# A change to a kernel

A Trainium2 kernel in raw Bass. Each change is traced through the code before it is run; then its result is given, and at the end why.

## The inputs

From the reference program:

~~~python
kernel_name = 'mk_metaformer_d1_conv_nchw256_r4_8d0fac'
~~~

The reference program's inputs, by name, type and shape:

~~~text
x: float32 [4, 64, 16, 16]
L0_conv_w_off: float32 [27, 64, 3, 3]
L0_conv_b_off: float32 [27]
L0_conv_w_dcn: float32 [64, 64, 3, 3]
L0_ffn_Wg: float32 [64, 8]
L0_ffn_bg: float32 [8]
L0_ffn_W1: float32 [8, 64, 256]
L0_ffn_b1: float32 [8, 256]
L0_ffn_W2: float32 [8, 256, 64]
L0_ffn_b2: float32 [8, 64]
~~~

## The kernel

This version passes the check below. Parts that the changes do not touch are left out, as marked.

~~~python
from contextlib import ExitStack
import concourse.bass as bass
from concourse import mybir
F32 = mybir.dt.float32
F32R = mybir.dt.float32r
I32 = mybir.dt.int32
U32 = mybir.dt.uint32
ACT = mybir.ActivationFunctionType
ALU = mybir.AluOpType
P = 128
NB, C, H, W = 4, 64, 16, 16
HW = H * W
NT = HW // P
KS = 3
TAPS = KS * KS
OM = 3 * TAPS
O = 64
E, HID = 8, 256
HC = HID // P
PAIRS = E // 2
ST = HW // P
RPT = P // W
HP, WP = H + 2, W + 2
GROUP = 3
UNITS = TAPS // GROUP
# ... lines 26 to 37 stand in the diff
             t1=(43, 47, 47, 51), stack=(54, 54, 54, 58), gate=(58, 59, 58, 62), logits=(60, 66, 60, 64),
             weights=(70, 71, 70, 76), spread0=(74, 74, 74, 81), spread1=(77, 78, 81, 83), xn=(-31, -33, -34, -33),
             fold=(110, 110, 114, 97))
ACT_AT = dict(hi=0, hats=(-11, -20, -20, -20), conv=(-26, -30, -30, -31), value=(-17, -23, -17, -19),
              half=(37, 39, 40, 40), stack=(54, 54, 54, 58), gate=(58, 56, 56, 61), tanh=(64, 66, 64, 70),
              weights=(69, 70, 70, 75), spread0=(73, 74, 74, 79), spread1=(77, 79, 78, 83), pad=(-42, -34, -35, -34))
DVE_AT = dict(lo=4, positions=(-18, -24, -24, -24), value=(-13, -19, -14, -15),
              product=(0, 0, 0, -12, -13, -14, -12, -13, -14, -12, -13, -14, -6, -7, -8, -6, -7, -8, -12, -13, -14,
                  -7, -14, -15, -13, -8, -9, -9, -3, -10, -7, -8, -9, -7, -8, -13), residual=(41, 41, 40, 41),
              stats=(46, 44, 44, 48), norm=(48, 51, 51, 55), top=(60, 64, 64, 68), gates=(64, 66, 66, 70),
# ... lines 48 to 61 stand in the diff
    return [b for b in range(first, NB) if BEATS * b + offsets[b] == beat]
def setup_due(beat, name):
    return [i for i in range(len(V_PIECES)) if SETUP_AT.get(f"{name}{i}") == beat]
def taps_due(beat, offset):
    slot, rest = divmod(beat - offset, TAP_BEATS)
    return [slot] if rest == 0 and 0 <= slot < SLOTS else []
def pieces_due(beat, offset):
    offsets = (offset,) * NB if isinstance(offset, int) else offset
    return [(b, piece) for b in range(1, NB) for piece in range(len(V_PIECES))
            if BEATS * b + offsets[b] + VALUE_STEP * piece == beat]
# ... lines 72 to 74 left out
def products_due(beat, offset):
    offsets = (offset,) * SLOTS if isinstance(offset, int) else offset
    return [slot for slot in range(GROUP, SLOTS) if TAP_BEATS * slot + offsets[slot] == beat]
def on_pool(u, j):
    return j in POOL_TILES[u]
def made(slot, pool):
    if slot < GROUP:
        return slot + 1
    if pool:
# ... lines 84 to 94 stand in the diff
    with ctx:
        def sb(name, shape, dt=F32):
            return ctx.enter_context(nc.sbuf_tensor(name, shape, dt))
        def ps(name):
            return ctx.enter_context(nc.psum_tensor(name, [P, 512], F32))
        def sem(name):
            return ctx.enter_context(nc.semaphore(name))
        xt = sb("xt", [P, NB * NT, C])
# ... lines 103 to 112 stand in the diff
        b2_col = sb("b2_col", [P, PAIRS])
        w2_sb = sb("w2_sb", [P, E, HC, O])
# ... lines 115 to 123 stand in the diff
        sel = sb("sel", [2 * E, PAIRS, 2 * O], F32R)
        grid = sb("grid", [P, W])
        eight = sb("eight", [P, E])
# ... lines 127 to 133 left out
        base = sb("base", [P, NT, OM])
# ... lines 135 to 139 left out
        xn1_hl = sb("xn1_hl", [P, NB * NT, 2 * C], F32R)
# ... lines 141 to 151 left out
        at = sb("at", [P, AT_RING, NT, GROUP, HW])
        a_hi = sb("a_hi", [P, A_RING, ST, HW], F32R)
        a_lo = sb("a_lo", [P, A_RING, ST, HW], F32R)
        v_hl = sb("v_hl", [P, NB, ST, TAPS, 2 * O], F32R)
        c1 = sb("c1", [O, 2, HW])
        c2 = sb("c2", [O, 2, HW])
        t1 = sb("t1", [O, NB, HW])
        st2 = sb("st2", [P, NT, 6])
# ... lines 160 to 170 stand in the diff
        topf = sb("topf", [P, NT, 2])
        diff = sb("diff", [P, NT])
        tanh_d = sb("tanh_d", [P, NT])
        pw = sb("pw", [P, NT, 2])
        onehot = sb("onehot", [P, NT, 2, E])
        gated = sb("gated", [P, NT, 2, E])
        wd = sb("wd", [P, NT, E])
# ... lines 178 to 184 stand in the diff
        bank_t = [ps("bank_t0"), ps("bank_t1")]
        bank_o = ps("bank_o")
        bank_p = ps("bank_p")
# ... lines 188 to 206 stand in the diff
        om_done, om_saved, omT, pos_ready, tanh_done, dist_ready, hats_ready, haty_ready = (
            sem(n) for n in ("om_done", "om_saved", "omT", "pos_ready", "tanh_done", "dist_ready", "hats_ready", "haty_ready"))
        v_done, v_hi, v_lo = sem("v_done"), sem("v_hi"), sem("v_lo")
        at_dve, at_pool = sem("at_dve"), sem("at_pool")
        tap_T, tap_hi, tap_lo, tap_mm = sem("tap_T"), sem("tap_hi"), sem("tap_lo"), sem("tap_mm")
        lo_half, t1_ready, t1T, var2, rstd2, xn2_ready, xn2T, x2s_ready = (
            sem(n) for n in ("lo_half", "t1_ready", "t1T", "var2", "rstd2", "xn2_ready", "xn2T", "x2s_ready"))
        lg_done, lg_saved, lgT, logit_ready, diff_ready, tanh_d_done, wd_ready, wdT, wt_ready, spread_done, spread_ready = (
            sem(n) for n in ("lg_done", "lg_saved", "lgT", "logit_ready", "diff_ready", "tanh_d_done", "wd_ready", "wdT", "wt_ready",
                             "spread_done", "spread_ready"))
        h_done, h_ready, y_done, tmp_ready, ya_ready, fold_done, fin_ready, stored = (
            sem(n) for n in ("h_done", "h_ready", "y_done", "tmp_ready", "ya_ready", "fold_done", "fin_ready", "stored"))
# ... lines 219 to 221 left out
        def _(sp):
            sp.dma_start(xt[:, 0:NT, :], x_tok[:, 0:NT, :]).then_inc(ld_xt0, 16)
            sp.dma_start(xt[:, NT:, :], x_tok[:, NT:, :]).then_inc(ld_xt1, 16)
# ... lines 225 to 244 stand in the diff
            sp.wait_ge(stored, 16 * NB)
        @block.gpsimd
        def _(pool):
            pool.memset(ident[:, :], 0.0).then_inc(pool_const, 1)
            pool.wait_ge(pool_const, 1)
            pool.affine_select(out=ident[:, :], in_=ident[:, :], compare_op=ALU.not_equal, fill=1.0, base=0,
                               pattern=[[-1, P]], channel_multiplier=1).then_inc(pool_const, 1)
            pool.memset(power[:, :], -0.5).then_inc(pool_const, 1)
            pool.iota(pidx[:, :], pattern=[[0, 1]], base=0, channel_multiplier=1).then_inc(pool_const, 1)
            pool.iota(grid[:, :], pattern=[[1, W]], base=0, channel_multiplier=0,
                      allow_small_or_imprecise_dtypes=True).then_inc(pool_const, 1)
            pool.iota(tapyx[:, 0:TAPS], pattern=[[1, KS], [0, KS]], base=-1, channel_multiplier=0,
                      allow_small_or_imprecise_dtypes=True).then_inc(pool_const, 1)
            pool.iota(tapyx[:, TAPS:], pattern=[[0, KS], [1, KS]], base=-1, channel_multiplier=0,
                      allow_small_or_imprecise_dtypes=True).then_inc(pool_const, 1)
            pool.memset(xpad[:, :, :, :].bitcast(F32), 0.0).then_inc(pool_const, 1)
            def rstd(var, src, dst, n, ready):
                pool.wait_ge(var, n)
                pool.wait_ge(pool_const, 3)
                pool.tensor_tensor(dst, src, power[:, 0:src.shape[1]], ALU.pow).then_inc(ready, 1)
            rstd(var1, ve1[:, 0:NT], rs1[:, 0:NT], 1, rstd1)
            pool.memset(sel_f[:, :, :, :], 0.0).then_inc(pool_chain, 1)
# ... lines 267 to 273 stand in the diff
            def product(u, taps=(0, GROUP)):
                b, g = divmod(u, UNITS)
                if b == 0:
# ... lines 277 to 281 left out
                if u >= AT_RING:
                    pool.wait_ge(tap_T, GROUP * (u - AT_RING + 1))
                k0, k1 = (g * GROUP + k for k in taps)
                shape = [P, k1 - k0, H, W]
                for j in range(NT):
                    if on_pool(u, j):
                        last = pool.tensor_tensor(
                            at[:, u % AT_RING, j, taps[0]:taps[1], :].rearrange("p k (y x) -> p k y x", x=W),
                            haty[:, b % 2, j, k0:k1, :].unsqueeze(3).broadcast_to(shape),
                            hats[:, b % 2, j, TAPS + k0:TAPS + k1, :].unsqueeze(2).broadcast_to(shape), ALU.mult)
                        last.then_inc(at_pool, 1)
            pool.wait_ge(pos_ready, 1)
            pool.tensor_tensor(dist[:, 1, :, :], pos[:, 0, 1, 0:2 * TAPS].unsqueeze(2).broadcast_to([P, 2 * TAPS, W]),
                               grid[:, :].unsqueeze(1).broadcast_to([P, 2 * TAPS, W]), ALU.subtract).then_inc(dist_ready, 1)
            pool.wait_ge(mask_ready, 1)
            pool.wait_ge(hats_ready, 1)
            pool.tensor_tensor(haty[:, 0, 1, :, :], hats[:, 0, 1, 0:TAPS, :],
                               mask[:, 0, 1, :].unsqueeze(2).broadcast_to([P, TAPS, H]), ALU.mult).then_inc(hats0_ready[1], 1)
            for k in range(GROUP):
                product(0, (k, k + 1))
            pool.iota(eight[:, :], pattern=[[1, E]], base=0, channel_multiplier=0,
                      allow_small_or_imprecise_dtypes=True).then_inc(eight_ready, 1)
            def distances(b):
                pool.wait_ge(pos_ready, b + 1)
                pool.wait_ge(hats_ready, b)
                pool.tensor_tensor(dist[:, :, :, :],
                                   pos[:, b % 2, :, 0:2 * TAPS].unsqueeze(3).broadcast_to([P, NT, 2 * TAPS, W]),
                                   grid[:, :].unsqueeze(1).unsqueeze(1).broadcast_to([P, NT, 2 * TAPS, W]),
                                   ALU.subtract).then_inc(dist_ready, 1)
            def masked_hats(b):
                pool.wait_ge(tanh_done, b + 1)
                pool.tensor_scalar(mask[:, b % 2, :, :], tanh_m[:, b % 2, :, :], 0.5, 0.5, ALU.mult, ALU.add).then_inc(mask_ready, 1)
                pool.wait_ge(mask_ready, b + 1)
                pool.wait_ge(hats_ready, b + 1)
                pool.tensor_tensor(haty[:, b % 2, :, :, :], hats[:, b % 2, :, 0:TAPS, :],
                                   mask[:, b % 2, :, :].unsqueeze(3).broadcast_to([P, NT, TAPS, H]), ALU.mult).then_inc(haty_ready, 1)
            for beat in range(LAST_BEAT + 1):
                for b in due(beat, POOL_AT["haty"], 1):
                    masked_hats(b)
                for b in due(beat, POOL_AT["dist"], 1):
# ... lines 322 to 332 stand in the diff
                    if 0 < j < PAIRS - (b == NB - 1):
                        pool.wait_ge(tmp_ready, PAIRS * b + j + 1)
                        if j > 1:
                            pool.wait_ge(ya_ready, (PAIRS - 1) * b + j - 1)
# ... lines 337 to 339 left out
                        pool.tensor_tensor(ya[:, j - 1, :], prev, tmp[:, j, :], ALU.add).then_inc(ya_ready, 1)
        @block.scalar
        def _(act):
            for half in range(2):
                act.dma_start(woff_raw[half * C:(half + 1) * C, :, :], w_off).then_inc(ld_woff, 16)
            act.wait_ge(pool_const, 3)
            act.activation(tanh_d[:, 0:1], power[:, 0:1], ACT.Gelu).then_inc(act_chain, 1)
            chain = [1]
            def chained(ins):
                chain[0] += 1
                ins.then_inc(act_chain, 1)
                act.wait_ge(act_chain, chain[0])
            def pad_image(b, bank, col):
                act.wait_ge(xn1T, b + 1)
                act.wait_ge(pool_const, CONSTS)
                act.activation(xpad[:, b, 1:1 + H, 1:1 + W],
                               bank[:, col:col + HW].rearrange("p (y x) -> p y x", x=W), ACT.Copy).then_inc(xpad_ready, 1)
                act.activation(xflat[:, b, :], bank[:, col:col + HW], ACT.Copy).then_inc(xflat_ready, 1)
            def save_offsets(b):
                act.wait_ge(om_done, b + 1)
                bank = bank_h[0] if b == 0 else bank_p
                act.activation(om_sb[:, b % 2, :], bank[0:2 * OM, 0:HW], ACT.Copy).then_inc(om_saved, 1)
            def hat_steps(b):
# ... lines 363 to 365 left out
                first = NT - 1 if b == 0 else 0
                chained(act.activation(adist[:, first:, :, :], dist[:, first:, :, :], ACT.Abs))
                act.activation(hats[:, b % 2, first:, :, :], adist[:, first:, :, :], ACT.Relu, bias=1.0, scale=-1.0).then_inc(hats_ready, 1)
            def value_hi(b, piece):
                st, k0, n = V_PIECES[piece]
                bank = V0_BANKS[piece] if b == 0 else bank_p
                act.wait_ge(v_done, len(V_PIECES) * b + piece + 1)
                act.activation(v_hl[:, b, st, k0:k0 + n, 0:O], bank[:, 0:n * O].rearrange("p (k o) -> p k o", o=O),
                               ACT.Copy).then_inc(v_hi, 1)
            act.wait_ge(ld_wdcn, 32)
            act.activation(wdcn_hi[:, :, :], wdcn_raw[:, :, :], ACT.Copy).then_inc(wdcn_hi_ready, 1)
            pad_image(0, bank_p, 0)
# ... lines 378 to 381 left out
            for beat in range(LAST_BEAT + 1):
                for slot in taps_due(beat, ACT_AT["hi"]):
                    act.wait_ge(tap_T, slot + 1)
                    if slot >= A_RING:
                        act.wait_ge(tap_mm, slot - A_RING + 1)
                    act.activation(a_hi[:, slot % A_RING, :, :].rearrange("p s t -> p (s t)"), t_bank(slot)[:, :],
# ... lines 388 to 397 stand in the diff
                for b in due(beat, ACT_AT["hats"], 1):
                    hat_steps(b)
                for b in due(beat, ACT_AT["tanh"]):
                    act.wait_ge(diff_ready, b + 1)
                    act.activation(tanh_d[:, :], diff[:, :], ACT.Tanh, scale=0.5).then_inc(tanh_d_done, 1)
                for b in due(beat, ACT_AT["half"]):
# ... lines 404 to 406 left out
                    act.activation(c1[:, b % 2, :], bank_o[O:2 * O, 0:HW], ACT.Copy).then_inc(lo_half, 1)
                for b in due(beat, ACT_AT["conv"], 1):
                    save_offsets(b)
                for b, piece in pieces_due(beat, ACT_AT["value"]):
                    value_hi(b, piece)
# ... lines 412 to 422 stand in the diff
                for half in range(2):
                    for b in due(beat, ACT_AT[f"spread{half}"]):
                        if b == NB - 1:
                            continue
                        act.wait_ge(spread_done, 2 * b + half + 1)
                        if b >= 2:
# ... lines 429 to 444 stand in the diff
            def chained(ins):
                chain[0] += 1
                ins.then_inc(dve_chain, 1)
                dve.wait_ge(dve_chain, chain[0])
            def norm_stats(tiles, ready):
                for t in tiles:
                    last = dve.bn_stats(st1[:, t, :], xt[:, t, :])
                chained(last)
                for t in tiles:
                    last = dve.bn_aggr(mv1[:, t, :], st1[:, t, :])
                chained(last)
                a, z = tiles[0], tiles[-1] + 1
                dve.tensor_scalar(ve1[:, a:z], mv1[:, a:z, 1], LN_C_EPS, None, ALU.add).then_inc(ready, 1)
            def norm_apply(tiles, n):
                dve.wait_ge(rstd1, n)
                for t in tiles:
                    last = dve.tensor_scalar(xn1[:, t, :], xt[:, t, :], mv1[:, t, 0:1], rs1[:, t:t + 1], ALU.subtract, ALU.mult)
                chained(last)
            def norm_split(tiles):
                a, z = tiles[0], tiles[-1] + 1
                chained(dve.tensor_copy(xn1_hl[:, a:z, 0:C], xn1[:, a:z, :]))
                dve.tensor_tensor(xn1_hl[:, a:z, C:], xn1[:, a:z, :], xn1_hl[:, a:z, 0:C].bitcast(F32),
                                  ALU.subtract).then_inc(xn1_ready, 1)
            def make_base():
                dve.wait_ge(pool_const, 7)
                dve.tensor_scalar(prow_i[:, :], pidx[:, :], W.bit_length() - 1, None, ALU.arith_shift_right)
                chained(dve.tensor_scalar(pcol_i[:, :], pidx[:, :], W - 1, None, ALU.bitwise_and))
                dve.tensor_copy(prow[:, :], prow_i[:, :])
                chained(dve.tensor_copy(pcol[:, :], pcol_i[:, :]))
                chained(dve.tensor_scalar(tapyx[:, 0:TAPS], tapyx[:, 0:TAPS], prow[:, 0:1], None, ALU.add))
# ... lines 475 to 480 left out
            def add_bias():
                dve.wait_ge(ld_boff, 16)
                dve.tensor_tensor(base[:, :, :], base[:, :, :], boff_bc[:, :].unsqueeze(1).broadcast_to([P, NT, OM]),
                                  ALU.add).then_inc(base_ready, 1)
            def positions(b):
# ... lines 486 to 488 left out
                dve.tensor_tensor(pos[:, b % 2, :, :], bank_p[:, 0:NT * 2 * OM].rearrange("p (j m) -> p j m", j=NT)[:, :, OM:],
                                  pos_a[:, :, :], ALU.add).then_inc(pos_ready, 1)
            def hats_0():
# ... lines 492 to 497 left out
                dve.tensor_scalar(mask[:, 0, :, :], tanh_m[:, 0, :, :], 0.5, 0.5, ALU.mult, ALU.add).then_inc(mask_ready, 1)
                dve.wait_ge(mask_ready, 1)
                dve.tensor_tensor(haty[:, 0, 0, :, :], hats[:, 0, 0, 0:TAPS, :],
                                  mask[:, 0, 0, :].unsqueeze(2).broadcast_to([P, TAPS, H]), ALU.mult).then_inc(hats0_ready[0], 1)
            def product(slot):
# ... lines 503 to 510 left out
                if u >= AT_RING:
                    dve.wait_ge(tap_T, GROUP * (u - AT_RING + 1))
                for j in range(NT):
                    if not on_pool(u, j):
                        dve.tensor_tensor(
                            at[:, u % AT_RING, j, slot % GROUP, :].rearrange("p (y x) -> p y x", x=W),
                            haty[:, b % 2, j, k, :].unsqueeze(2).broadcast_to([P, H, W]),
                            hats[:, b % 2, j, TAPS + k, :].unsqueeze(1).broadcast_to([P, H, W]), ALU.mult).then_inc(at_dve, 1)
            def value_lo(b, piece):
                st, k0, n = V_PIECES[piece]
                bank = V0_BANKS[piece] if b == 0 else bank_p
                dve.wait_ge(v_hi, len(V_PIECES) * b + piece + 1)
                dve.tensor_tensor(v_hl[:, b, st, k0:k0 + n, O:], bank[:, 0:n * O].rearrange("p (k o) -> p k o", o=O),
                                  v_hl[:, b, st, k0:k0 + n, 0:O].bitcast(F32), ALU.subtract).then_inc(v_lo, 1)
            def split(hi, lo, raw, ready):
                chained(dve.tensor_copy(hi, raw))
                dve.tensor_tensor(lo, raw, hi.bitcast(F32), ALU.subtract).then_inc(ready, 1)
            first, rest = list(range(NT)), list(range(NT, NB * NT))
            make_base()
            dve.wait_ge(ld_xt0, 16)
            norm_stats(first, var1)
            add_bias()
            norm_apply(first, 1)
            norm_split(first)
            dve.wait_ge(ld_woff, 32)
# ... lines 536 to 543 stand in the diff
            positions(0)
            dve.wait_ge(pos_ready, 1)
            hats_0()
            for slot in range(GROUP):
                product(slot)
            def finish(b):
                dve.wait_ge(fold_done, b + 1)
                dve.tensor_tensor(fin[:, b, :], bank_c[0:O, 0:HW], t1[:, b, :], ALU.add).then_inc(fin_ready, 1)
            for beat in range(LAST_BEAT + 1):
# ... lines 553 to 560 left out
                    product(slot)
                for slot in taps_due(beat, DVE_AT["lo"]):
                    dve.wait_ge(tap_hi, slot + 1)
# ... lines 564 to 574 stand in the diff
                    if b == 0:
                        dve.wait_ge(ld_xc, 16)
                    dve.wait_ge(lo_half, b + 1)
                    chained(dve.tensor_tensor(c2[:, b % 2, :], c1[:, b % 2, :], xc[:, b, :], ALU.add))
                    dve.tensor_tensor(t1[:, b, :], bank_o[0:O, 0:HW], c2[:, b % 2, :], ALU.add).then_inc(t1_ready, 1)
                for b in due(beat, DVE_AT["stats"]):
                    dve.wait_ge(t1T, b + 1)
                    for j in range(NT):
                        last = dve.bn_stats(st2[:, j, :], bank_c[:, j * O:(j + 1) * O])
                    chained(last)
                    for j in range(NT):
                        last = dve.bn_aggr(mv2[:, b % 2, j, :], st2[:, j, :])
                    chained(last)
# ... lines 588 to 608 stand in the diff
                    chained(last)
                    dve.tensor_tensor(diff[:, :], top[:, :, 0], top[:, :, 1], ALU.subtract).then_inc(diff_ready, 1)
                    for j in range(NT):
                        last = dve.max_index(topi[:, j, :], top[:, j, :], logit[:, j, :])
                    chained(last)
                    chained(dve.tensor_copy(topf[:, :, :], topi[:, :, 0:2]))
                    if b == 0:
                        dve.wait_ge(eight_ready, 1)
                    dve.tensor_tensor(onehot[:, :, :, :], eight[:, :].unsqueeze(1).unsqueeze(1).broadcast_to([P, NT, 2, E]),
                                      topf[:, :, :].unsqueeze(3).broadcast_to([P, NT, 2, E]), ALU.is_equal)
                for b in due(beat, DVE_AT["gates"]):
                    dve.wait_ge(tanh_d_done, b + 1)
                    dve.tensor_scalar(pw[:, :, 0], tanh_d[:, :], 0.5, 0.5, ALU.mult, ALU.add)
                    chained(dve.tensor_scalar(pw[:, :, 1], tanh_d[:, :], -0.5, 0.5, ALU.mult, ALU.add))
                    chained(dve.tensor_tensor(gated[:, :, :, :], onehot[:, :, :, :],
                                              pw[:, :, :].unsqueeze(3).broadcast_to([P, NT, 2, E]), ALU.mult))
                    chained(dve.tensor_tensor(wd[:, :, :], gated[:, :, 0, :], gated[:, :, 1, :], ALU.add))
                    split(wd_hl[:, :, 0:E], wd_hl[:, :, E:], wd[:, :, :], wd_ready)
                for half in range(2):
                    for b in due(beat, DVE_AT[f"spread{half}"], NB - 1):
                        dve.wait_ge(spread_done, 2 * b + half + 1)
                        dve.tensor_copy(spread[:, b % 2, 2 * half:2 * half + 2, :].rearrange("p j t -> p (j t)"),
                                        bank_c[:, :]).then_inc(spread_ready, 1)
                for b, j in second_products(beat):
                    dve.wait_ge(y_done, PAIRS * b + j + 1)
                    dve.wait_ge(spread_ready, 2 * b + j // 2 + 1)
                    if b > 0:
                        dve.wait_ge(ya_ready, (PAIRS - 1) * (b - 1) + max(j, 1))
                    dve.scalar_tensor_tensor(tmp[:, j, :], Y_BANKS[b][j][:, 0:HW], b2_col[:, j:j + 1], spread[:, b % 2, j, :],
                                             ALU.add, ALU.mult).then_inc(tmp_ready, 1)
# ... lines 639 to 643 left out
        def _(pe):
            released = {}
            def take(name, sem_, value):
                if name in released:
                    pe.wait_ge(*released[name])
                released[name] = (sem_, value)
# ... lines 650 to 654 left out
            def conv(b):
                bank = bank_h[0] if b == 0 else bank_p
# ... lines 657 to 670 left out
            def value(b, piece):
                st, k0, n = V_PIECES[piece]
                count = len(V_PIECES) * b + piece + 1
                if b == 0:
                    bank = V0_BANKS[piece]
                    released[("c", "y", "o", "h1")[piece]] = (v_lo, count)
                else:
                    bank = bank_p
                    take("p", v_lo, count)
                pe.wait_ge(wdcn_ready, 1)
                pe.wait_ge(xflat_ready, b + 1)
                src = xflat[:, b, st * P:(st + 1) * P]
                pe.matmul(bank[:, 0:n * O], src, wdcn_hi[:, k0:k0 + n, :], start=True, stop=False)
                pe.matmul(bank[:, 0:n * O], src, wdcn_lo[:, k0:k0 + n, :], start=False, stop=True).then_inc(v_done, 1)
            def keep_warm(n, bank):
                for _ in range(n):
                    pe.matmul(bank[:, 0:P], ident[:, :], ident[:, :], start=True, stop=True)
            pe.wait_ge(pool_const, 2)
            keep_warm(WARM, bank_y)
            released["p"] = (xflat_ready, 1)
            transpose_xn(0, bank_p, 0)
            pe.wait_ge(woff_ready, 1)
# ... lines 693 to 697 left out
            keep_warm(WARM_TAPS, bank_t[1])
            def sample(slot):
                b, k = divmod(slot, TAPS)
                pe.wait_ge(tap_lo, slot + 1)
# ... lines 702 to 705 left out
                for st in range(ST):
                    for part in (a_hi, a_lo):
                        last = pe.matmul(bank_o[:, 0:HW], v_hl[:, b, st, k, :], part[:, slot % A_RING, st, :],
# ... lines 709 to 744 stand in the diff
                pe.wait_ge(fold_ready, 1)
                last_b = b == NB - 1
                pe.wait_ge(ya_ready, (PAIRS - 1) * (b + 1) - last_b)
                last = pe.matmul(bank_c[0:O, 0:HW], fold[:, :], ya[:, PAIRS - 2 - last_b, :], start=True, stop=not last_b)
                if last_b:
                    pe.wait_ge(tmp_ready, PAIRS * NB)
                    last = pe.matmul(bank_c[0:O, 0:HW], fold[:, :], tmp[:, PAIRS - 1, :], start=False, stop=True)
                last.then_inc(fold_done, 1)
            for beat in range(LAST_BEAT + 1):
                for slot in taps_due(beat, PE_AT["tap"]):
                    pe.wait_ge(at_dve, made(slot, False))
                    pe.wait_ge(at_pool, made(slot, True))
                    last_tap = max((t for t in range(slot) if t_bank(t) is t_bank(slot)), default=None)
                    if last_tap is not None:
                        pe.wait_ge(tap_lo, last_tap + 1)
                    if slot == 3:
                        pe.wait_ge(v_lo, len(V_PIECES))
                    for st in range(ST):
                        for j in range(NT):
                            last = pe.transpose(t_bank(slot)[:, st * HW + j * P:st * HW + (j + 1) * P],
                                                at[:, slot // GROUP % AT_RING, j, slot % GROUP, st * P:(st + 1) * P], ident[:, :])
# ... lines 766 to 768 left out
                for b in due(beat, PE_AT["xn"], 1):
                    take("p", xflat_ready, b + 1)
                    transpose_xn(b, bank_p, 0)
# ... lines 772 to 778 left out
                for b in due(beat, PE_AT["t1"]):
                    take("c", xn2_ready, b + 1)
                    pe.wait_ge(t1_ready, b + 1)
                    for j in range(NT):
                        last = pe.transpose(bank_c[:, j * O:(j + 1) * O], t1[:, b, j * P:(j + 1) * P], ident[0:O, 0:O])
                    last.then_inc(t1T, 1)
                for b in due(beat, PE_AT["stack"]):
# ... lines 786 to 803 stand in the diff
                    pe.wait_ge(wd_ready, b + 1)
                    for j in range(NT):
                        last = pe.transpose(bank_c[0:2 * E, j * P:(j + 1) * P], wd_hl[:, j, :].bitcast(F32), ident[:, :])
                    last.then_inc(wdT, 1)
                for half in range(2):
                    for b in due(beat, PE_AT[f"spread{half}"]):
                        take("c", spread_ready, 2 * b + half + 1)
                        pe.wait_ge(wt_ready, b + 1)
                        pe.wait_ge(sel_ready, 1)
# ... lines 813 to 823 stand in the diff
            experts_out(PAIRS * NB - 1)
            fold_experts(NB - 1)
def kernel(**inputs):
    import numpy as np
    import concourse.bacc as bacc
    from concourse.bass_utils import run_bass_kernel_spmd
    x = np.asarray(inputs["x"])
    w_off = np.asarray(inputs["L0_conv_w_off"])
    b_off = np.asarray(inputs["L0_conv_b_off"])
    order = np.concatenate([np.arange(TAPS) * 2, np.arange(TAPS) * 2 + 1, np.arange(2 * TAPS, 3 * TAPS)])
    arrays = {
        "x_tok": x.reshape(NB, C, NT, P).transpose(3, 0, 2, 1).reshape(P, NB * NT, C),
        "x_ch": x.reshape(NB, C, HW).transpose(1, 0, 2),
        "w_off": w_off[order].reshape(OM, C, TAPS).transpose(1, 2, 0),
        "b_off": b_off[order],
# ... lines 839 to 848 stand in the diff
    args = [nc.dram_tensor(n, a.shape, mybir.dt.from_np(a.dtype), kind="ExternalInput").ap() for n, a in arrays.items()]
    out = nc.dram_tensor("out_0", (NB, C, HW), F32, kind="ExternalOutput").ap()
    metaformer_kernel(nc, *args, out)
    r = run_bass_kernel_spmd(nc, [arrays], core_ids=[0])
    return r.results[0]["out_0"].reshape(NB, C, H, W)
~~~

## The check

Each version is built for the chip and then run in the instruction-level simulator with its race detector on. The run must end, and the outputs must be finite and agree with the reference within bounds. A version can fail by a data race, a semaphore race, a deadlock, NaN or inf, wrong values, a read of memory that it has not written, or a refusal by the build. The simulator fills memory that was never written with NaN and refuses most reads of bytes that still belong to an earlier tile.

## Change 1, to the kernel above

~~~diff
--- before.py
+++ after.py
@@ -26,12 +26,12 @@
 SLOTS = NB * TAPS
 TAP_BEATS = 4
 BEATS = TAP_BEATS * TAPS
-W1_CHUNKS = 2
 V_PIECES = [(st, lo, n) for st in range(ST) for lo, n in ((0, 5), (5, 4))]
 LN_C_EPS, LN_T_EPS = 1e-6, 1e-5
-AT_RING, A_RING, H_RING = 4, 6, 4
+AT_RING, A_RING, H_RING = 4, 6, 3
 T_WIDE = 12
 LAG = 1
+HALF = E // 2
 WARM = 10
 WARM_TAPS = 8
 PE_AT = dict(tap=0, sample=8, conv=(-27, -32, -31, -32), om=(-23, -28, -27, -28), value=(-15, -21, -17, -17),
@@ -48,14 +48,13 @@
               xn=(-34, -36, -39, -36), fin=(111, 111, 111, 98), spread0=(75, 75, 75, 79), spread1=(79, 79, 79, 83))
 POOL_AT = dict(dist=(-19, -28, -28, -28), haty=(-12, -19, -19, -15), product=(3, 5, 3, 3, 3, 3, 3, 3, 3, 3, 3, -1),
                rstd=(42, 41, 40, 45))
-SETUP_AT = dict(w1_hi0=11, w1_hi1=29, w1_lo0=40, w1_lo1=41, sel=31, v0_0=3, v0_1=6, v0_2=1, v0_3=1)
+SETUP_AT = dict(sel=31, v0_0=3, v0_1=6, v0_2=1, v0_3=1)
 VALUE_STEP = 6
-FFN_AT = [[67, 74, 77, 83, 88, 93, 97, 105],
-          [69, 74, 77, 83, 88, 98, 100, 104],
-          [71, 74, 85, 89, 91, 92, 97, 106],
-          [74, 77, 80, 81, 82, 86, 89, 89]]
+FFN_AT = [[71, 80, 91, 101],
+          [72, 80, 93, 102],
+          [73, 87, 92, 100],
+          [74, 81, 84, 89]]
 POOL_TILES = [(1,), (0, 1), (1,), (0, 1), (0, 1), (1,), (0, 1), (0, 1), (0, 1), (0, 1), (0, 1), (0, 1)]
-W1_POOL = [True, False]
 LAST_BEAT = BEATS * (NB - 1) + FFN_AT[-1][-1]
 def due(beat, offset, first=0):
     offsets = (offset,) * NB if isinstance(offset, int) else offset
@@ -84,11 +83,11 @@
         return GROUP + sum(on_pool(u, j) for u in range(1, slot // GROUP + 1) for j in range(NT))
     return GROUP + sum(not on_pool(t // GROUP, j) for t in range(GROUP, slot + 1) for j in range(NT))
 def first_products(beat):
-    return [(b, e) for b in range(NB) for e in range(E) if BEATS * b + FFN_AT[b][e] == beat]
+    return [(b, j) for b in range(NB) for j in range(PAIRS) if BEATS * b + FFN_AT[b][j] == beat]
 def second_products(beat):
     def through(s):
-        first = sum(BEATS * b + FFN_AT[b][e] <= s for b in range(NB) for e in range(E))
-        return (first if s == LAST_BEAT else max(0, first - LAG)) // 2
+        first = sum(BEATS * b + FFN_AT[b][j] <= s for b in range(NB) for j in range(PAIRS))
+        return first if s == LAST_BEAT else max(0, first - LAG)
     return [divmod(n, PAIRS) for n in range(through(beat - 1), through(beat))]
 def metaformer_kernel(nc, x_tok, x_ch, w_off, b_off, w_dcn, wg, bg, w1, b1, w2, b2, out):
     ctx = ExitStack()
@@ -103,10 +102,8 @@
         xc = sb("xc", [C, NB, HW])
         woff_raw = sb("woff_raw", [P, TAPS, OM])
         wdcn_raw = sb("wdcn_raw", [P, TAPS, O])
-        w1_raw = sb("w1_raw", [P, E // 2, HID])
-        w1_half_hi = sb("w1_half_hi", [P, E // 2, HID], F32R)
-        w1_half_lo = sb("w1_half_lo", [P, E // 2, HID], F32R)
-        wg_raw = sb("wg_raw", [P, E])
+        w1_sb = sb("w1_sb", [P, HALF, HID])
+        wg_sb = sb("wg_sb", [C, E])
         boff_bc = sb("boff_bc", [P, OM])
         bg_bc = sb("bg_bc", [P, E])
         b1_col = sb("b1_col", [P, E * HC])
@@ -115,9 +112,6 @@
         woff = sb("woff", [P, TAPS, 2 * OM], F32R)
         wdcn_hi = sb("wdcn_hi", [P, TAPS, O], F32R)
         wdcn_lo = sb("wdcn_lo", [P, TAPS, O], F32R)
-        w1_hi = sb("w1_hi", [P, E, HID], F32R)
-        w1_lo = sb("w1_lo", [P, E, HID], F32R)
-        wg_hl = sb("wg_hl", [P, 2 * E], F32R)
         ident = sb("ident", [P, P])
         fold = sb("fold", [P, O])
         sel_f = sb("sel_f", [2 * E, PAIRS, 2, O])
@@ -160,11 +154,9 @@
         mv2 = sb("mv2", [P, 2, NT, 2])
         ve2 = sb("ve2", [P, 2, NT])
         rs2 = sb("rs2", [P, 2, NT])
-        xn2 = sb("xn2", [P, NT, C])
-        xn2_hl = sb("xn2_hl", [P, NT, 2 * C], F32R)
-        x2s = sb("x2s", [P, 2, HW], F32R)
-        lg_sb = sb("lg_sb", [2 * E, HW])
-        lg_a = sb("lg_a", [P, NT, E])
+        xn2 = sb("xn2", [P, NT, 2, C])
+        x2s = sb("x2s", [P, 2, HW])
+        lg_sb = sb("lg_sb", [E, HW])
         logit = sb("logit", [P, NT, E])
         top = sb("top", [P, NT, 8])
         topi = sb("topi", [P, NT, 8], U32)
@@ -178,7 +170,7 @@
         wd_hl = sb("wd_hl", [P, NT, 2 * E], F32R)
         wt = sb("wt", [2 * E, HW], F32R)
         spread = sb("spread", [P, 2, PAIRS, HW])
-        hid = sb("hid", [P, H_RING, HC, HW])
+        hid = sb("hid", [P, H_RING, 2, HC, HW])
         tmp = sb("tmp", [P, PAIRS, HW])
         ya = sb("ya", [P, 3, HW])
         fin = sb("fin", [O, NB, HW])
@@ -188,19 +180,19 @@
         bank_c = ps("bank_c")
         bank_h = [ps("bank_h0"), ps("bank_h1")]
         bank_y = ps("bank_y")
-        Y_BANKS = [[bank_y] * PAIRS] * (NB - 2) + [[bank_y, bank_p] * 2, [bank_y, bank_p, *bank_t]]
-        def h_bank(n):
-            return bank_h[n % 2] if n < E * (NB - 1) else [*bank_h, bank_o][n % 3]
+        Y_BANKS = [[bank_y] * PAIRS] * (NB - 2) + [[bank_y, bank_p] * 2] * 2
+        def h_banks(n):
+            return bank_t if n >= PAIRS * (NB - 2) and n % 2 else bank_h
         def t_bank(slot):
             return (bank_t + bank_h)[slot % 4] if slot < T_WIDE else bank_t[slot % 2]
         V0_BANKS = [bank_c, bank_y, bank_o, bank_h[1]]
         ld_xt0, ld_xt1, ld_xc, ld_woff, ld_wdcn = (sem(n) for n in ("ld_xt0", "ld_xt1", "ld_xc", "ld_woff", "ld_wdcn"))
         ld_w1, ld_w2, ld_wg, ld_boff, ld_bias = (sem(n) for n in ("ld_w1", "ld_w2", "ld_wg", "ld_boff", "ld_bias"))
         pool_const = sem("pool_const")
-        base_ready, woff_ready, wdcn_ready, wg_ready, w1_lo_ready, w1_copied, fold_ready, sel_ready, eight_ready = (
-            sem(n) for n in ("base_ready", "woff_ready", "wdcn_ready", "wg_ready", "w1_lo_ready", "w1_copied", "fold_ready", "sel_ready", "eight_ready"))
+        base_ready, woff_ready, wdcn_ready, fold_ready, sel_ready, eight_ready = (
+            sem(n) for n in ("base_ready", "woff_ready", "wdcn_ready", "fold_ready", "sel_ready", "eight_ready"))
         hats0_ready = [sem("hats0_ready0"), sem("hats0_ready1")]
-        wdcn_hi_ready, w1_hi_ready, mask_ready = sem("wdcn_hi_ready"), sem("w1_hi_ready"), sem("mask_ready")
+        wdcn_hi_ready, mask_ready = sem("wdcn_hi_ready"), sem("mask_ready")
         dve_chain, act_chain, pool_chain = sem("dve_chain"), sem("act_chain"), sem("pool_chain")
         var1, rstd1, xn1_ready, xn1T, xpad_ready, xflat_ready = (
             sem(n) for n in ("var1", "rstd1", "xn1_ready", "xn1T", "xpad_ready", "xflat_ready"))
@@ -225,20 +217,13 @@
             sp.dma_start(boff_bc[:, :], b_off.partition_broadcast(P)).then_inc(ld_boff, 16)
             for half in range(2):
                 sp.dma_start(wdcn_raw[half * C:(half + 1) * C, :, :], w_dcn).then_inc(ld_wdcn, 16)
-            for half in range(2):
-                sp.dma_start(wg_raw[half * C:(half + 1) * C, :], wg).then_inc(ld_wg, 16)
-            sp.dma_start(w1_raw[:, :, :], w1).then_inc(ld_w1, 16)
+            sp.dma_start(wg_sb[:, :], wg).then_inc(ld_wg, 16)
+            sp.dma_start(w1_sb[:, :, :], w1).then_inc(ld_w1, 16)
             sp.dma_start(xc[:, :, :], x_ch).then_inc(ld_xc, 16)
             sp.dma_start(bg_bc[:, :], bg.partition_broadcast(P)).then_inc(ld_bias, 16)
             sp.dma_start(b1_col[:, :], b1).then_inc(ld_bias, 16)
             sp.dma_start(b2_col[:, :], b2).then_inc(ld_bias, 16)
             sp.dma_start(w2_sb[:, :, :, :], w2).then_inc(ld_w2, 16)
-            for dst, part, ready in ((w1_hi, w1_half_hi, w1_hi_ready), (w1_lo, w1_half_lo, w1_lo_ready)):
-                sp.wait_ge(ready, W1_CHUNKS)
-                for half in range(2):
-                    for rows in range(2):
-                        sp.dma_start(dst[rows * C:(rows + 1) * C, half * E // 2:(half + 1) * E // 2, :].bitcast(F32),
-                                     part[half * C:(half + 1) * C, :, :].bitcast(F32)).then_inc(w1_copied, 16)
             for b in range(NB):
                 sp.wait_ge(fin_ready, b + 1)
                 sp.dma_start(out[b], fin[:, b, :]).then_inc(stored, 16)
@@ -267,7 +252,7 @@
             for i, row in enumerate((0, -E)):
                 pool.wait_ge(pool_chain, i + 1)
                 pool.affine_select(out=sel_f[:, :, :, :], in_=sel_f[:, :, :, :], compare_op=ALU.not_equal, fill=1.0,
-                                   base=row, pattern=[[-2, PAIRS], [-1, 2], [0, O]], channel_multiplier=1).then_inc(pool_chain, 1)
+                                   base=row, pattern=[[-1, PAIRS], [-HALF, 2], [0, O]], channel_multiplier=1).then_inc(pool_chain, 1)
             pool.wait_ge(wdcn_hi_ready, 1)
             pool.tensor_tensor(wdcn_lo[:, :, :], wdcn_raw[:, :, :], wdcn_hi[:, :, :].bitcast(F32), ALU.subtract).then_inc(wdcn_ready, 1)
             rstd(var1, ve1[:, NT:], rs1[:, NT:], 2, rstd1)
@@ -322,11 +307,6 @@
                     distances(b)
                 for u in units_due(beat, POOL_AT["product"]):
                     product(u)
-                for i in setup_due(beat, "w1_lo"):
-                    if W1_POOL[i]:
-                        pool.wait_ge(w1_hi_ready, i + 1)
-                        es = slice(i * E // 2 // W1_CHUNKS, (i + 1) * E // 2 // W1_CHUNKS)
-                        pool.tensor_tensor(w1_half_lo[:, es, :], w1_raw[:, es, :], w1_half_hi[:, es, :].bitcast(F32), ALU.subtract).then_inc(w1_lo_ready, 1)
                 for b in due(beat, POOL_AT["rstd"]):
                     rstd(var2, ve2[:, b % 2, :], rs2[:, b % 2, :], b + 1, rstd2)
                 for b, j in second_products(beat):
@@ -388,10 +368,6 @@
                                    ACT.Copy).then_inc(tap_hi, 1)
                 for b in due(beat, ACT_AT["pad"], 1):
                     pad_image(b, bank_p, 0)
-                for i in setup_due(beat, "w1_hi"):
-                    act.wait_ge(ld_w1, 16)
-                    es = slice(i * E // 2 // W1_CHUNKS, (i + 1) * E // 2 // W1_CHUNKS)
-                    act.activation(w1_half_hi[:, es, :], w1_raw[:, es, :], ACT.Copy).then_inc(w1_hi_ready, 1)
                 if beat == SETUP_AT["sel"]:
                     act.wait_ge(pool_chain, 3)
                     act.activation(sel[:, :, :], sel_f[:, :, :, :].rearrange("r j e o -> r j (e o)"), ACT.Copy).then_inc(sel_ready, 1)
@@ -412,11 +388,11 @@
                 for b in due(beat, ACT_AT["stack"]):
                     act.wait_ge(xn2T, b + 1)
                     if b >= 2:
-                        act.wait_ge(h_done, E * (b - 1))
+                        act.wait_ge(h_done, PAIRS * (b - 1))
                     act.activation(x2s[:, b % 2, :], bank_c[:, 0:HW], ACT.Copy).then_inc(x2s_ready, 1)
                 for b in due(beat, ACT_AT["gate"]):
                     act.wait_ge(lg_done, b + 1)
-                    act.activation(lg_sb[:, :], bank_c[0:2 * E, 0:HW], ACT.Copy).then_inc(lg_saved, 1)
+                    act.activation(lg_sb[:, :], bank_c[0:E, 0:HW], ACT.Copy).then_inc(lg_saved, 1)
                 for b in due(beat, ACT_AT["weights"]):
                     act.wait_ge(wdT, b + 1)
                     act.activation(wt[:, :], bank_c[0:2 * E, 0:HW], ACT.Copy).then_inc(wt_ready, 1)
@@ -429,16 +405,18 @@
                             act.wait_ge(tmp_ready, PAIRS * (b - 1))
                         act.activation(spread[:, b % 2, 2 * half:2 * half + 2, :].rearrange("p j t -> p (j t)"),
                                        bank_c[:, :], ACT.Copy).then_inc(spread_ready, 1)
-                for b, e in first_products(beat):
-                    n = E * b + e
+                for b, j in first_products(beat):
+                    n = PAIRS * b + j
                     act.wait_ge(h_done, n + 1)
                     if n == 0:
                         act.wait_ge(ld_bias, 48)
                     if n >= H_RING:
-                        act.wait_ge(y_done, (n - H_RING) // 2 + 1)
-                    for c in range(HC):
-                        act.activation(hid[:, n % H_RING, c, :], h_bank(n)[:, c * HW:(c + 1) * HW], ACT.Gelu,
-                                       bias=b1_col[:, e * HC + c:e * HC + c + 1]).then_inc(h_ready, 1)
+                        act.wait_ge(y_done, n - H_RING + 1)
+                    for half in range(2):
+                        for c in range(HC):
+                            col = (j + HALF * half) * HC + c
+                            act.activation(hid[:, n % H_RING, half, c, :], h_banks(n)[half][:, c * HW:(c + 1) * HW], ACT.Gelu,
+                                           bias=b1_col[:, col:col + 1]).then_inc(h_ready, 1)
         @block.vector
         def _(dve):
             chain = [0]
@@ -536,8 +514,6 @@
             split(woff[:, :, 0:OM], woff[:, :, OM:], woff_raw[:, :, :], woff_ready)
             dve.wait_ge(ld_xt1, 16)
             norm_stats(rest, var1)
-            dve.wait_ge(ld_wg, 32)
-            split(wg_hl[:, 0:E], wg_hl[:, E:], wg_raw[:, :], wg_ready)
             dve.tensor_copy(fold[0:O, :], ident[0:O, 0:O])
             dve.tensor_copy(fold[O:, :], ident[O:, O:]).then_inc(fold_ready, 1)
             dve.wait_ge(base_ready, 1)
@@ -564,11 +540,6 @@
                     dve.tensor_tensor(a_lo[:, slot % A_RING, :, :].rearrange("p s t -> p (s t)"), t_bank(slot)[:, :],
                                       a_hi[:, slot % A_RING, :, :].bitcast(F32).rearrange("p s t -> p (s t)"),
                                       ALU.subtract).then_inc(tap_lo, 1)
-                for i in setup_due(beat, "w1_lo"):
-                    if not W1_POOL[i]:
-                        dve.wait_ge(w1_hi_ready, i + 1)
-                        es = slice(i * E // 2 // W1_CHUNKS, (i + 1) * E // 2 // W1_CHUNKS)
-                        dve.tensor_tensor(w1_half_lo[:, es, :], w1_raw[:, es, :], w1_half_hi[:, es, :].bitcast(F32), ALU.subtract).then_inc(w1_lo_ready, 1)
                 for piece in setup_due(beat, "v0_"):
                     value_lo(0, piece)
                 for b in due(beat, DVE_AT["residual"]):
@@ -588,21 +559,18 @@
                     dve.tensor_scalar(ve2[:, b % 2, :], mv2[:, b % 2, :, 1], LN_T_EPS, None, ALU.add).then_inc(var2, 1)
                 for b in due(beat, DVE_AT["norm"]):
                     dve.wait_ge(rstd2, b + 1)
-                    for j in range(NT):
-                        last = dve.tensor_scalar(xn2[:, j, :], bank_c[:, j * O:(j + 1) * O], mv2[:, b % 2, j, 0:1],
-                                                 rs2[:, b % 2, j:j + 1], ALU.subtract, ALU.mult)
-                    chained(last)
                     if b > 0:
                         dve.wait_ge(xn2T, b)
-                    split(xn2_hl[:, :, 0:C], xn2_hl[:, :, C:], xn2[:, :, :], xn2_ready)
+                    for j in range(NT):
+                        last = dve.tensor_scalar(xn2[:, j, :, :], bank_c[:, j * O:(j + 1) * O].unsqueeze(1).broadcast_to([P, 2, C]),
+                                                 mv2[:, b % 2, j, 0:1], rs2[:, b % 2, j:j + 1], ALU.subtract, ALU.mult)
+                    last.then_inc(xn2_ready, 1)
                 for b in due(beat, DVE_AT["top"]):
                     dve.wait_ge(lgT, b + 1)
                     if b == 0:
                         dve.wait_ge(ld_bias, 48)
-                    lg = bank_c[:, 0:NT * 2 * E].rearrange("p (j m) -> p j m", j=NT)
-                    chained(dve.tensor_tensor(lg_a[:, :, :], lg[:, :, 0:E],
-                                              bg_bc[:, :].unsqueeze(1).broadcast_to([P, NT, E]), ALU.add))
-                    dve.tensor_tensor(logit[:, :, :], lg[:, :, E:], lg_a[:, :, :], ALU.add).then_inc(logit_ready, 1)
+                    dve.tensor_tensor(logit[:, :, :], bank_c[:, 0:NT * E].rearrange("p (j m) -> p j m", j=NT),
+                                      bg_bc[:, :].unsqueeze(1).broadcast_to([P, NT, E]), ALU.add).then_inc(logit_ready, 1)
                     dve.wait_ge(logit_ready, b + 1)
                     for j in range(NT):
                         last = dve.max(top[:, j, :], logit[:, j, :])
@@ -709,36 +677,35 @@
                                          start=(k == 0 and st == 0 and part is a_hi),
                                          stop=(k == TAPS - 1 and st == ST - 1 and part is a_lo))
                 last.then_inc(tap_mm, 1)
-            def hidden(b, e):
-                n = E * b + e
+            def hidden(b, j):
+                n = PAIRS * b + j
                 if n == 0:
                     pe.wait_ge(tap_lo, T_WIDE)
-                    pe.wait_ge(w1_copied, 16 * 8)
-                if e == 0:
+                    pe.wait_ge(ld_w1, 16)
+                if j == 0:
                     pe.wait_ge(x2s_ready, b + 1)
-                last_expert = max((m for m in range(n) if h_bank(m) is h_bank(n)), default=None)
-                if last_expert is not None:
-                    pe.wait_ge(h_ready, HC * (last_expert + 1))
+                if h_banks(n) is bank_t:
+                    pe.wait_ge(tap_lo, SLOTS)
+                last_pair = max((m for m in range(n) if h_banks(m) is h_banks(n)), default=None)
+                if last_pair is not None:
+                    pe.wait_ge(h_ready, 2 * HC * (last_pair + 1))
                 for c in range(HC):
-                    dst = h_bank(n)[:, c * HW:(c + 1) * HW]
-                    pe.matmul(dst, w1_hi[:, e, c * P:(c + 1) * P], x2s[:, b % 2, :], start=True, stop=False)
-                    last = pe.matmul(dst, w1_lo[:, e, c * P:(c + 1) * P], x2s[:, b % 2, :], start=False, stop=True)
+                    for half in range(2):
+                        rows = slice(half * C, (half + 1) * C)
+                        last = pe.matmul(h_banks(n)[half][:, c * HW:(c + 1) * HW], w1_sb[rows, j, c * P:(c + 1) * P],
+                                         x2s[rows, b % 2, :], start=True, stop=True)
                 last.then_inc(h_done, 1)
             def experts_out(n):
                 b, j = divmod(n, PAIRS)
                 if n == 0:
                     pe.wait_ge(ld_w2, 16)
                 bank = Y_BANKS[b][j]
-                if bank is bank_y or bank is bank_p:
-                    take("y" if bank is bank_y else "p", tmp_ready, PAIRS * b + j + 1)
-                else:
-                    pe.wait_ge(tap_lo, SLOTS)
+                take("y" if bank is bank_y else "p", tmp_ready, n + 1)
                 pe.wait_ge(h_ready, HC * 2 * (n + 1))
                 for c in range(HC):
                     for half in range(2):
-                        e = 2 * j + half
-                        last = pe.matmul(bank[O * half:O * half + O, 0:HW], w2_sb[:, e, c, :], hid[:, (E * b + e) % H_RING, c, :],
-                                         start=(c == 0), stop=(c == HC - 1))
+                        last = pe.matmul(bank[O * half:O * half + O, 0:HW], w2_sb[:, j + HALF * half, c, :],
+                                         hid[:, n % H_RING, half, c, :], start=(c == 0), stop=(c == HC - 1))
                 last.then_inc(y_done, 1)
             def fold_experts(b):
                 take("c", fin_ready, b + 1)
@@ -786,18 +753,18 @@
                     take("c", x2s_ready, b + 1)
                     pe.wait_ge(xn2_ready, b + 1)
                     for j in range(NT):
-                        last = pe.transpose(bank_c[:, j * P:(j + 1) * P], xn2_hl[:, j, :].bitcast(F32), ident[:, :])
+                        last = pe.transpose(bank_c[:, j * P:(j + 1) * P], xn2[:, j, :, :].rearrange("p h c -> p (h c)"), ident[:, :])
                     last.then_inc(xn2T, 1)
                 for b in due(beat, PE_AT["gate"]):
                     take("c", lg_saved, b + 1)
-                    pe.wait_ge(wg_ready, 1)
+                    pe.wait_ge(ld_wg, 16)
                     pe.wait_ge(x2s_ready, b + 1)
-                    pe.matmul(bank_c[0:2 * E, 0:HW], wg_hl[:, :], x2s[:, b % 2, :], start=True, stop=True).then_inc(lg_done, 1)
+                    pe.matmul(bank_c[0:E, 0:HW], wg_sb[:, :], x2s[0:C, b % 2, :], start=True, stop=True).then_inc(lg_done, 1)
                 for b in due(beat, PE_AT["logits"]):
                     pe.wait_ge(lg_saved, b + 1)
                     take("c", logit_ready, b + 1)
                     for j in range(NT):
-                        last = pe.transpose(bank_c[:, j * 2 * E:(j + 1) * 2 * E], lg_sb[:, j * P:(j + 1) * P], ident[0:2 * E, 0:2 * E])
+                        last = pe.transpose(bank_c[:, j * E:(j + 1) * E], lg_sb[:, j * P:(j + 1) * P], ident[0:E, 0:E])
                     last.then_inc(lgT, 1)
                 for b in due(beat, PE_AT["weights"]):
                     take("c", wt_ready, b + 1)
@@ -813,11 +780,10 @@
                         for j in range(2):
                             last = pe.matmul(bank_c[:, j * HW:(j + 1) * HW], sel[:, 2 * half + j, :], wt[:, :], start=True, stop=True)
                         last.then_inc(spread_done, 1)
-                for b, e in first_products(beat):
-                    hidden(b, e)
-                    issued = E * b + e + 1
-                    if issued > LAG and (issued - LAG) % 2 == 0:
-                        experts_out((issued - LAG) // 2 - 1)
+                for b, j in first_products(beat):
+                    hidden(b, j)
+                    if PAIRS * b + j >= LAG:
+                        experts_out(PAIRS * b + j - LAG)
                 for b in due(beat, PE_AT["fold"]):
                     if b < NB - 1:
                         fold_experts(b)
@@ -839,10 +805,10 @@
         "w_dcn": np.asarray(inputs["L0_conv_w_dcn"]).reshape(O, C, TAPS).transpose(1, 2, 0),
         "wg": np.asarray(inputs["L0_ffn_Wg"]),
         "bg": np.asarray(inputs["L0_ffn_bg"]),
-        "w1": np.asarray(inputs["L0_ffn_W1"]).reshape(2, E // 2, C, HID).transpose(0, 2, 1, 3).reshape(P, E // 2, HID),
+        "w1": np.asarray(inputs["L0_ffn_W1"]).reshape(2, HALF, C, HID).transpose(0, 2, 1, 3).reshape(P, HALF, HID),
         "b1": np.asarray(inputs["L0_ffn_b1"]).reshape(E * HC, P).T,
         "w2": np.asarray(inputs["L0_ffn_W2"]).reshape(E, HC, P, O).transpose(2, 0, 1, 3),
-        "b2": np.asarray(inputs["L0_ffn_b2"]).reshape(PAIRS, 2 * O).T,
+        "b2": np.asarray(inputs["L0_ffn_b2"]).reshape(2, HALF, O).transpose(0, 2, 1).reshape(2 * O, HALF),
     }
     arrays = {f"in_{n}": np.ascontiguousarray(a) for n, a in arrays.items()}
     nc = bacc.Bacc("TRN2", target_bir_lowering=False, num_devices=1)
~~~

### Trace

1. Inventory, in the diff's order.
 - Constants: `W1_CHUNKS` goes, `H_RING` 4→3, `HALF=4`; `SETUP_AT`, `FFN_AT` (4x4 per-pair beats) and `W1_POOL` change.
 - `first_products`/`second_products` now run over pairs.
 - Buffers: `w1_sb`, `wg_sb`, `xn2` [P,2,2,C], `x2s` F32, `lg_sb` [E,HW], `hid` [P,3,2,2,HW]. The hi/lo copies go.
 - Banks: `h_banks(n)` is `bank_h`, or `bank_t` for odd n≥8; `Y_BANKS` uses y and p for images 2 and 3.
 - Semaphores `wg_ready`, `w1_*` go. SP makes one `wg` and one `w1` load and no copies.
 - Pool: the `sel_f` pattern changes, the w1 work goes.
 - ACT: stack wait, gate copy, Gelu loop. DVE: wg split and w1 work go; norm and logits change.
 - PE: `hidden`, `experts_out`, stack, gate, logits. Host: the `w1` line writes `HALF` for `E // 2`; the `b2` layout changes.

2. Weight layout. `w1.reshape(2, HALF, C, HID).transpose(0, 2, 1, 3)` puts expert 4*half+j at rows half*64+c, column block j. `hidden` reads `w1_sb[rows, j, ...]`, the same expert. `b1_col` column is `(j + HALF*half)*HC + c` and `w2_sb[:, j + HALF*half, c, :]` agrees. `b2` becomes row half*64+o, column j for expert 4*half+j. Does the spread agree? `base=row, pattern=[[-1,PAIRS],[-HALF,2],[0,O]]` is zero at partition j+4e, and at j+4e+8 for base -8, the hi and lo rows of `wt`. All five use one pairing.

3. Loads. `wg_sb` gets one DMA of 16, and PE waits `ld_wg, 16`. `w1_sb` gets one DMA of 16, and PE waits `ld_w1, 16` at n=0. No printed waiter for 32 on `ld_wg`, nor for `w1_copied`, is left. The DVE wg split went with its chain waits; next come `fold` copies from `ident`, covered by the `pool_const` 7 wait in `make_base`. `norm_stats(rest)` keeps its own chains.

4. Norm. DVE writes `xn2[:, j, :, :]` from `bank_c[...].unsqueeze(1).broadcast_to([P, 2, C])`: one PSUM tensor input and two fp32 pointer scalars, legal. Can image b overwrite data that PE still transposes? `dve.wait_ge(xn2T, b)` now stands before the writes. `last.then_inc(xn2_ready, 1)` stands on j=1; j=0 precedes it on DVE, whose queue the Trainium skill gives as strict FIFO. PE waits `xn2_ready` before writing `bank_c`.

5. Stack. The transpose input is [P,128] F32 against `ident`. Its output rows 0-63 and 64-127 are two copies of the normed channels, so `x2s[rows]` supplies both halves. ACT overwrites `x2s[b%2]` after `h_done >= 4*(b-1)`: b=2 waits 4, image 0's four pairs; b=3 waits 8. The gate read of that image was issued on PE before those pairs. Closed.

6. Gate. `wg_sb` [64,8] by `x2s[0:C]` gives [8,256]; ACT copies `bank_c[0:E]`; PE transposes [8,128] blocks with `ident[0:E,0:E]` to columns j*8. DVE reads 16 columns as [P,2,8] and adds the bias. The logit read carries `logit_ready` and is waited on before `max`. Shapes agree.

7. Hidden matmuls on half arrays. Each has K=64 from partition 0 or 64, both operands on the same rows, M=128, N=256 fp32. The Trainium skill (TensorE) allows start partitions 0/32/64/96 and lets different row tiles run concurrently, while the PSUM page forbids different row tiles in one bank. Do the halves share a bank? `h_banks(n)[half]` puts half 0 in element 0 and half 1 in element 1. c=0 and c=1 of one half share both bank and row tile. Each has `start=True, stop=True`, so clearing the bank's bits loses no sum. `last.then_inc(h_done, 1)` sits on the fourth; the skill gives matmul completion in program order, so all four are done.

8. Reuse of hidden banks. n=0 waits `tap_lo` 12, past the wide taps on `bank_h`. n=1 waits `h_ready` 4, pair 0's four Gelus. n=8 waits 32 (pair 7). n=9 is the first on `bank_t`; it waits `tap_lo` 36, the last DVE read of all taps, and DVE's read follows ACT's through `tap_hi`. n=15 waits 4*(13+1)=56. Could n=9's wait hang? Its beat is 72+87=159; slot 35 is transposed at 140 and its low part is due at 144. It cannot.

9. `hid` ring. n=3 overwrites slot 0 after `y_done >= 1`; n=15 after 13, so pair 12 is consumed. `experts_out(n-3)` is issued with `hidden(n-2)`, before `hidden(n)`, so no cycle. `experts_out(n)` waits `h_ready` 4(n+1), and Gelu gives four per pair.

10. Output banks. n=8 takes y with release `tmp_ready` 8. n=9 takes p; the prior release is the last `v_lo` count, 16, whose value matmul was at beat 91+18=109, while n=9's output is issued at 164. n=10 takes y after 9, n=15 takes p after 14. `bank_o` is no longer a hidden bank.

11. Schedule. Pair beats are 71,80,91,101; 108,116,129,138; 145,159,164,172; 182,189,192,197. Do second products match PE? `through` at 80 is 1, giving pair 0, and PE issues `experts_out(0)` there. At 189 it gives pair 12. At 197 it gives pairs 14 and 15; PE issues 14 in the loop and 15 after it.

12. Cycles against the kept tables. Fold 0 is at 110, with pair 3 at 108; fold 1 at 146, pair 7 at 145; fold 2 at 186, pair 11 at 182. DVE's finish of image 2 is at 183 and blocks until PE's 186. Does PE need later DVE work before that? The 184 weights step needs `wd_ready` 4 from beat 178, and fold needs `ya_ready` 9 from pair 11 at 182. It does not. DVE's spread at 187 waits on PE's 189 spread, which needs `fin_ready` 3 from 183 and precedes `hidden(13)`. Pair 14 needs `spread_ready` 8, from DVE at 191. The `ya` reuse wait stands in left-out lines.

13. Space. Some 28 KiB of w1 buffers go, 4 KiB of `w1_sb` comes, and `hid` grows from 8 to 12 KiB. The total falls.

14. Weighing. No fault was met in layout, waits, banks or schedule. The riskiest new access is the pair of half-array matmuls; `h_banks(n)[half]` closes it by giving each row half its own bank, and `tap_lo, SLOTS` closes the move to `bank_t`. The remaining doubt is in left-out lines and the legality of fp32 at row 64, which the Trainium skill's start-partition rule permits. The forecast is a pass.

Verdict before the run: it passes the check (chance of passing: 88 in 100).

### Result

The version passed the check. It also gave the right result on a Trainium2 chip.

## Why change 1 passed

A near version deadlocked:

~~~text
DeadlockException: Deadlock detected!
simulate(): machine quiescent with 10 timeline(s) still parked — deadlock:
  Core 0: DVE waits for PE, PE waits for PL, PL waits for DVE.
  Core 0: DVE is stuck at I-1031 (TensorTensor, kernel.py:527): fold_done (Sem171) is 2 and must be >= 3. PE I-1931 (Matmult, kernel.py:715) would add 1, but PE is stuck at it; 1 more instruction would add to it.
  Core 0: PE is stuck at I-1931 (Matmult, kernel.py:715): ya_ready (Sem170) is 8 and must be >= 9. PL I-211 (TensorTensor, kernel.py:320) would add 1, but comes 1 instruction after I-210, where PL is stuck; 2 more instructions would add to it.
[cut]
~~~

From that version to this one:

~~~diff
--- before.py
+++ after.py
@@ -54,5 +54,5 @@
           [72, 80, 93, 102],
           [73, 87, 92, 100],
-          [76, 81, 84, 89]]
+          [74, 81, 84, 89]]
 POOL_TILES = [(1,), (0, 1), (1,), (0, 1), (0, 1), (1,), (0, 1), (0, 1), (0, 1), (0, 1), (0, 1), (0, 1)]
 LAST_BEAT = BEATS * (NB - 1) + FFN_AT[-1][-1]
~~~

The tightest point is the lag between a pair's products. With `LAG = 1`, `second_products` releases pair 11, the last of image 2, only on the beat of pair 12. `FFN_AT[3][0]` is 74, so that beat is 36·3 + 74 = 182. DVE's `finish(2)` comes at 36·2 + 111 = 183, one beat later, and PE's fold of image 2 at 72 + 114 = 186. So DVE writes pair 11's `tmp` before it blocks on `fold_done`.

The near version has 76, which puts pair 12 at 184. DVE then reaches `dve.wait_ge(fold_done, b + 1)` at 183 with pair 11's product at 184, behind that wait on the same queue. The message shows the ring: DVE needs `fold_done` 3, PE needs `ya_ready` 9 (3·3) and has 8, and Pool is stuck one instruction before the add that would give it. The message says only that PL waits for DVE; the wait is likely `pool.wait_ge(tmp_ready, PAIRS * b + j + 1)`, here 12.

The deciding rule is that an engine runs its program in order, so a wait placed ahead of the work that would satisfy it, through other engines, never ends.

The trace in hindsight. The forecast was right. Step 12 decided it: finish of image 2 "is at 183", pair 11 "at 182", and the fold at 186, with the question whether PE needs later DVE work answered no. Recounted, all three beats hold, and the margin on DVE is one beat. Step 14 ranked the half-array matmuls as the riskiest access and did not name this margin. The `ya` reuse in step 12 rested on left-out lines, as it says. The result settles step 14's doubt about fp32 operands at row 64: the version gave the right result on the chip.

To carry over. When a beat table is rewritten and a lag ties one item's second step to the next item's first, compare that later beat with every blocking wait on the same engine whose condition depends on the lagged step, especially where one image ends and the next begins.
